# A change to a kernel

A Trainium2 kernel in raw Bass. Each change is traced through the code before it is run; then its result is given, and at the end why.

## The inputs

From the reference program:

~~~python
kernel_name = 'mk_conv_preact_d4_conv_nchw16_29c659'
~~~

The reference program's inputs, by name, type and shape:

~~~text
x: float32 [1, 16, 2048, 2048]
L0_conv_weights: float32 [15, 16, 16]
L0_conv_bias: float32 [15]
L1_conv_weights: float32 [15, 16, 16]
L1_conv_bias: float32 [15]
L2_conv_weights: float32 [15, 16, 16]
L2_conv_bias: float32 [15]
L3_conv_weights: float32 [15, 16, 16]
L3_conv_bias: float32 [15]
~~~

## The kernel

This version passes the check below. Parts that the changes do not touch are left out, as marked.

~~~python
from collections import namedtuple
from contextlib import ExitStack
import numpy as np
import concourse.bass as bass
from concourse import mybir
LAYERS = 4
CH = 16
BLK = 128
SUB = 8
GRP = BLK // SUB
CG = GRP // 4
GW = BLK + GRP
LOOK = 3
SLOTS = 4
ROWS = 6 * CH
FEATS = 5 * CH
EPS = 1e-5
U_, V_, E_, B_, P_, Q_ = (slice(CH * k, CH * k + CH) for k in range(6))
(D_DIA, D_GAM, D_TRACE, D_RHO, D_TOTAL, R_DIA, SWAP, R_GAM, SAME, S_DIA, S_GAM, ALL_TRACE, R_RHO, S_RHO,
 ALL_TOTAL) = range(15)
Step = namedtuple("Step", "t i j k kind tail slot par off group prev")
Step.__doc__ = """One mirrored pair of blocks (i, j) and (j, i).
t: its number; kind: 'diag' (i == j) or 'off'; k: (j - i) mod blocks; tail: the last steps, k = blocks / 2;
slot, par: load buffer and parity; off: off-diagonal steps before it; group: number of its column block j in order of use."""
def main_step(j, k, nb, prev=None):
    spj = nb // 2
    return Step(j * spj + k, (j + nb - k) % nb, j, k, "off" if k else "diag", False, k % SLOTS, k % 2,
                j * (spj - 1) + max(k - 1, 0), j, prev)
def tail_step(q, nb, prev=None):
    spj = nb // 2
    return Step(nb * spj + q, q + spj, q, spj, "off", True, q % SLOTS, q % 2, nb * (spj - 1) + q, nb + q, prev)
def walk(eng, nb, step):
    spj = nb // 2
    step(main_step(0, 0, nb))
    def column(j):
        for k in range(1, spj):
            step(main_step(j, k, nb, main_step(j, k - 1, nb)))
    column(0)
    step(main_step(1, 0, nb, main_step(0, spj - 1, nb)))
    with eng.Fori(1, nb - 1) as j:
        column(j)
        step(main_step(j + 1, 0, nb, main_step(j, spj - 1, nb)))
    column(nb - 1)
    for q in range(spj):
        step(tail_step(q, nb, tail_step(q - 1, nb) if q else main_step(nb - 1, spj - 1, nb)))
def ahead(s, nb):
    spj = nb // 2
    if s.tail:
        return tail_step(s.j + LOOK, nb) if s.j + LOOK < spj else None
    if s.k + LOOK < spj:
        return main_step(s.j, s.k + LOOK, nb)
    if isinstance(s.j, int) and s.j == nb - 1:
        return tail_step(s.k + LOOK - spj, nb)
    return main_step(s.j + 1, s.k + LOOK - spj, nb)
def constants(n):
    eye = np.eye
    ca = np.arange(BLK)
    sub = (ca[:, None] % SUB == np.arange(SUB)).astype(np.float32)
    chan = (ca[:, None] // SUB == np.arange(CH)).astype(np.float32)
# ... lines 60 to 64 left out
    part = np.arange(BLK)
    def gram_place(first):
        m = np.zeros((BLK, FEATS))
        m[:, first:first + CH] = chan / (4. * n * n)
        return m
    def channel_spread(first):
        m = np.zeros((FEATS, BLK))
        m[first:first + CH] = chan.T / 2
        return m
    pieces = {
        "ident": eye(BLK),
        "sub": sub,
        "half_chan": chan / 2,
        "mean": np.full((BLK, BLK), 1. / n),
        "gram_s": gram_place(3 * CH),
        "gram_t": gram_place(4 * CH),
        "feat_scale": np.broadcast_to(np.where(f < 3 * CH, 1. / n, -2. / n), (BLK, FEATS)),
        "blocks": ((f[:, None] // CH == f // CH) & (f >= 3 * CH)) | ((f[:, None] < 3 * CH) & (f < 3 * CH)),
        "energy": same_group * energy[r // CH],
# ... lines 84 to 102 left out
    pick_channel = np.tile(np.repeat(eye(CH), SUB, axis=1), (3, 1))
    pick_group = np.tile(np.repeat(eye(GRP), BLK, axis=1), (3, 1))
    return blob, where, pick_channel, pick_group
def build(nc, x, weights, biases, const_f32, const_channel, const_group, out, where):
    F32, BF16 = mybir.dt.float32, mybir.dt.bfloat16
    ALU, ACT, AX = mybir.AluOpType, mybir.ActivationFunctionType, mybir.AxisListType
    n = x.shape[2]
    nb = n // BLK
    spj = nb // 2
# ... lines 112 to 114 left out
    ds = bass.ds
# ... lines 116 to 120 left out
    with ctx:
        def sb(name, shape, dt=F32):
            return ctx.enter_context(nc.sbuf_tensor(name, shape, dt))
        def sem(name):
            return ctx.enter_context(nc.semaphore(name))
        TILE = CH * BLK
        xt = sb("xt", [BLK, SLOTS, TILE])
        yt = sb("yt", [BLK, SLOTS, TILE])
        st0 = sb("st0", [BLK, 2, GRP, GW])
        late = sb("late", [BLK, 6 * TILE])
        const = sb("const", [BLK, const_f32.shape[1]])
        both_slots = sb("both_slots", [BLK, max(2 * steps * CH, 2 * n)])
        row_slots = both_slots[:, 0:steps * CH]
        col_slots = both_slots[:, steps * CH:2 * steps * CH]
        shared = sb("shared", [BLK, 2, 4 * BLK])
        jsum, t_sb = shared[:, :, 0:nb * GRP], shared
        gram = sb("gram", [BLK, 2, BLK])
        dia = sb("dia", [BLK, nb, CH])
        lowrank = sb("lowrank", [112, 2, n], BF16)
        colterm = sb("colterm", [48, 2, n], BF16)
        moving = sb("moving", [112, 2 * 2 * GRP * BLK], BF16)
        wt = sb("wt", [CH, LAYERS, 15, CH])
        bias_sb = sb("bias_sb", [1, LAYERS, 15])
        beta = sb("beta", [1, LAYERS])
        brow = sb("brow", [1, LAYERS, ROWS])
        step_m = sb("step_m", [97, LAYERS, ROWS])
# ... lines 147 to 163 left out
        ones = sb("ones", [1, 256])
        st1 = late[:, 0:2 * GRP * GW].rearrange("p (s g w) -> p s g w", s=2, g=GRP)
        f1 = late[:, 0:nb * FEATS].rearrange("p (i f) -> p i f", f=FEATS)
        f1s = late[:, nb * FEATS:2 * nb * FEATS].rearrange("p (i f) -> p i f", f=FEATS)
        parts = late[0:112, 0:n].bitcast(BF16).rearrange("p (s n) -> p s n", s=2)
        at_b = 2 * GRP * GW
        wsize = LAYERS * 6 * ROWS
        place = [late[0:CH, at_b + m * wsize:at_b + (m + 1) * wsize].rearrange("p (l r o) -> p l r o", l=LAYERS, r=6)
                 for m in range(2)]
        spread = late[:, at_b:at_b + 2 * nb * GRP * SUB].rearrange("p (s v a) -> p s v a", s=2, a=SUB)
        terms = both_slots[0:112, 0:2 * n].rearrange("p (s n) -> p s n", s=2)
        at_c = at_b + 2 * wsize
        coef_d = late[0:FEATS, 3 * TILE:3 * TILE + SUB * BLK].rearrange("f (k c a) -> f k c a", k=SUB, c=CH)
        dterm = late[:, 5 * TILE:5 * TILE + n].rearrange("p (v a) -> p v a", a=SUB)
        masked = late[:, at_c:at_c + TILE]
        f2 = late[0:FEATS, 0:3 * n].rearrange("f (i a r g) -> f i a r g", a=SUB, r=3, g=GRP)
        wtmp = late[0:CH, at_c + TILE:at_c + TILE + 4 * LAYERS * CH].rearrange("p (k l o) -> p k l o", k=4, l=LAYERS)
        at_i = at_c + TILE + 4 * LAYERS * CH
        row_i, col_i = (late[:, at_i + m * nb * CH:at_i + (m + 1) * nb * CH].rearrange("p (i c) -> p i c", c=CH)
                        for m in range(2))
        gtmp = late[:, at_c:at_c + 2 * BLK].rearrange("p (k w) -> p k w", k=2)
        junk = [(shared[:, ch // 4, 256 + 64 * (ch % 4):320 + 64 * (ch % 4)] if ch < 8
                 else late[:, at_i + 64 * (ch - 8):at_i + 64 * (ch - 7)]).bitcast(BF16) for ch in range(CH)]
        st = [st0, st1]
        out_ij = [late[:, b * TILE:(b + 1) * TILE].rearrange("p (g b) -> p g b", g=GRP) for b in range(2)]
        out_ji = [late[:, (2 + b) * TILE:(3 + b) * TILE].rearrange("p (c a) -> p c a", c=CH) for b in range(2)]
        out_jit = late[:, 4 * TILE:5 * TILE].rearrange("p (q w) -> p q w", q=4)
        ps = ctx.enter_context(nc.psum_tensor("ps", [BLK, 8, 512], F32))
        def c(name):
            rows, at, width = where[name]
            return const[0:rows, at:at + width]
        ident, sub = c("ident"), c("sub")
        x_in = [sem(f"x_in{s}") for s in range(SLOTS)]
        y_in = [sem(f"y_in{s}") for s in range(SLOTS)]
        const_in, weights_in, lowrank_in = sem("const_in"), sem("weights_in"), sem("lowrank_in")
        onehot_set, zeroed = sem("onehot_set"), sem("zeroed")
        place_done, matrices_in, beta_done = sem("place_done"), sem("matrices_in"), sem("beta_done")
        yt_ready, yt_used, st_ready = sem("yt_ready"), sem("yt_used"), sem("st_ready")
        gram_step, gram_used = sem("gram_step"), sem("gram_used")
        rows_done, dia_masked, dia_done = sem("rows_done"), sem("dia_masked"), sem("dia_done")
        pool_own, dve_own = sem("pool_own"), sem("dve_own")
        rows_folded = sem("rows_folded")
        to_pe, from_pe = sem("to_pe"), sem("from_pe")
        f2_ready, f2_done, root_in, root_out = sem("f2_ready"), sem("f2_done"), sem("root_in"), sem("root_out")
        terms_ready = sem("terms_ready")
        terms_b, terms_a = sem("terms_b"), sem("terms_a")
        colterm_done, middle_done = sem("colterm_done"), sem("middle_done")
# ... lines 211 to 215 left out
        ji_stored = [sem(f"ji_stored{b}") for b in range(2)]
        def wait(eng, s, value):
            if not (isinstance(value, int) and value <= 0):
                eng.wait_ge(s, value)
        pass1_loads = steps // SLOTS
        def slot_turn(s):
            return s.t // SLOTS if isinstance(s.t, int) else s.j * (spj // SLOTS) + s.k // SLOTS
        def par_turn(s):
            return s.t // 2 if isinstance(s.t, int) else s.j * (spj // 2) + s.k // 2
        def ji_before(s):
            if s.tail:
                return nb * (spj // 2 - 1 + s.par) + s.j // 2
            return s.j * (spj // 2 - 1 + s.par) + (s.k - 1) // 2
        def gram_index(s):
            return nb * 2 + s.j if s.tail else 2 * s.j + (s.kind == "off")
        moved_sums = [row_slots[:, k * nb * GRP:(k + 1) * nb * GRP] for k in range(2)]
        block = ctx.enter_context(nc.Block())
        @block.sync
        def _(sp):
            sp.dma_start(const[:, :], const_f32).then_inc(const_in, 16)
            def held(v):
                if not isinstance(v, int):
                    sp.compute_val(v)
                return v
            def load1(s):
                sp.dma_start(yt[:, s.slot].rearrange("p (c b) -> p c b", c=CH),
                             x_rows[s.j, :, :, s.i, :]).then_inc(y_in[s.slot], 16)
                sp.dma_start(xt[:, s.slot].rearrange("p (c b) -> p c b", c=CH),
                             x_rows[s.i, :, :, s.j, :]).then_inc(x_in[s.slot], 16)
            def load2(s):
                sp.dma_start(yt[:, s.slot].rearrange("p (c b) -> p c b", c=CH),
                             x_rows[s.j, :, :, s.i, :]).then_inc(y_in[s.slot], 16)
                for a in range(SUB):
                    sp.dma_start(xt[a:BLK:SUB, s.slot].rearrange("p (g b) -> p g b", g=GRP),
                                 x_chan[:, s.i, a, :, s.j, :]).then_inc(x_in[s.slot], 16)
            first = [main_step(0, k, nb) for k in range(LOOK)]
            for s in first:
                load1(s)
            for layer in range(LAYERS):
                sp.dma_start(wt[:, layer], weights[layer].rearrange("k c o -> c k o")).then_inc(weights_in, 16)
                sp.dma_start(bias_sb[:, layer], biases[layer].rearrange("(z k) -> z k", z=1)).then_inc(weights_in, 16)
            sp.wait_ge(zeroed, 1)
            for p in range(2):
                for i in range(nb):
                    sp.dma_start(lowrank[0:48, p, i * BLK:(i + 1) * BLK], const_channel).then_inc(lowrank_in, 16)
                for q in range(2):
                    sp.dma_start(moving[64:112, (2 * p + q) * TILE:(2 * p + q + 1) * TILE],
                                 const_group).then_inc(lowrank_in, 16)
            def pass1(s):
                nxt = ahead(s, nb)
                if nxt:
                    nxt = nxt._replace(i=held(nxt.i), j=held(nxt.j))
                t, turned = held(s.t), held(2 * s.t)
                masked_count = held(s.prev.j + 1) if s.prev and s.prev.kind == "diag" else 0
                wait(sp, dia_masked, masked_count)
                wait(sp, st_ready, t)
                wait(sp, rows_done, t)
                wait(sp, yt_ready, turned)
                if nxt:
                    load1(nxt)
                else:
                    load2(first[s.t + LOOK - steps])
            walk(sp, nb, pass1)
            sp.wait_ge(place_done, 1)
            for m, dst in enumerate((step_m, step_mean)):
                for rb in range(6):
                    sp.dma_start(dst[rb * CH:(rb + 1) * CH], place[m][:, :, rb, :]).then_inc(matrices_in, 16)
            sp.wait_ge(beta_done, 1)
            sp.dma_start(step_mean[96:97], brow[:, :, :]).then_inc(matrices_in, 16)
            def store_ji(s):
                if s.kind == "off":
                    i, j = held(s.i), held(s.j)
                    wait(sp, ji_copied, held(4 * s.off + 4))
                    sp.dma_start(out_rows[j, :, :, i, :], out_ji[s.par]).then_inc(ji_stored[s.par], 16)
            def pass2(s):
                nxt = ahead(s, nb)
                if not s.prev:
                    sp.wait_ge(st_ready, steps)
                    sp.wait_ge(rows_done, steps)
                    sp.wait_ge(yt_ready, 2 * steps)
                if nxt:
                    nxt = nxt._replace(i=held(nxt.i), j=held(nxt.j))
                    wait(sp, yt2_used, held(4 * s.t))
                    load2(nxt)
                if s.prev:
                    store_ji(s.prev)
            walk(sp, nb, pass2)
            store_ji(tail_step(spj - 1, nb))
            for b in range(2):
                sp.wait_ge(ij_stored[b], 16 * SUB * steps // 2)
                sp.wait_ge(ji_stored[b], 16 * (nb * (spj // 2 - 1 + b) + spj // 2))
        @block.gpsimd
        def _(pool):
            own = [0]
            def link(ins):
                own[0] += 1
                ins.then_inc(pool_own, 1)
                pool.wait_ge(pool_own, own[0])
            pool.wait_ge(const_in, 16)
            for b in range(2):
                for k in range(2):
                    last = nc.gpsimd.tensor_copy(st[b][:, k, :, BLK:GW],
                                                 c("onehot").rearrange("p (g w) -> p g w", g=GRP))
            last.then_inc(onehot_set, 1)
            nc.gpsimd.memset(lowrank[:, :, :], 0.0)
            nc.gpsimd.memset(moving[:, :], 0.0).then_inc(zeroed, 1)
            def masked_diagonal(s):
                pool.wait_ge(x_in[s.slot], 16 * (slot_turn(s) + 1))
                wait(pool, dia_done, s.j)
                nc.gpsimd.tensor_tensor(masked.rearrange("p (c b) -> p c b", c=CH),
                                        xt[:, s.slot].rearrange("p (c b) -> p c b", c=CH),
                                        ident.unsqueeze(1).to_broadcast([BLK, CH, BLK]),
                                        ALU.mult).then_inc(dia_masked, 1)
            masked_diagonal(main_step(0, 0, nb))
            pool.wait_ge(weights_in, 16 * 2 * LAYERS)
            coefs, mean_coefs = place
            def w(k):
                return wt[:, :, k, :]
            def put(dst, a, b, op=ALU.add):
                link(nc.gpsimd.tensor_tensor(dst, a, b, op))
            def neg(dst, a):
                link(nc.gpsimd.tensor_scalar(dst, a, -1.0, None, ALU.mult))
            link(nc.gpsimd.memset(coefs, 0.0))
            link(nc.gpsimd.memset(mean_coefs, 0.0))
            UR, VR, ER, BR, PR, QR = range(6)
# ... lines 341 to 368 left out
            mb = mean_coefs
            def more(rb, cols, a, op=ALU.add):
                put(mb[:, :, rb, cols], mb[:, :, rb, cols], a, op)
            for rb, r, s_ in ((UR, R_RHO, S_RHO), (VR, R_GAM, S_GAM), (ER, R_DIA, S_DIA)):
# ... lines 373 to 385 left out
            link(nc.gpsimd.tensor_scalar(td, w(D_TOTAL), 1.0 / n, None, ALU.mult))
            more(ER, E_, td)
            own[0] += 1
            nc.gpsimd.tensor_tensor(mb[:, :, BR, E_], mb[:, :, BR, E_], td, ALU.subtract).then_inc(pool_own, 1)
            pool.wait_ge(pool_own, own[0])
            nc.gpsimd.memset(col[:, 7:8], 0.0).then_inc(place_done, 1)
            with pool.Fori(1, nb) as j:
                masked_diagonal(main_step(j, 0, nb))
            pool.wait_ge(rows_done, steps)
            slots = row_slots[:, 0:nb * spj * CH].rearrange("p (j k c) -> p j k c", j=nb, k=spj)
            tail = row_slots[:, nb * spj * CH:].rearrange("p (j c) -> p j c", c=CH)
            link(nc.gpsimd.tensor_copy(row_i, slots[:, :, 0]))
            for k in range(1, spj):
                nc.gpsimd.tensor_tensor(row_i[:, 0:nb - k], row_i[:, 0:nb - k], slots[:, k:nb, k], ALU.add)
                link(nc.gpsimd.tensor_tensor(row_i[:, nb - k:nb], row_i[:, nb - k:nb], slots[:, 0:k, k], ALU.add))
            nc.gpsimd.tensor_tensor(row_i[:, spj:nb], row_i[:, spj:nb], tail, ALU.add).then_inc(rows_folded, 1)
            pool.wait_ge(from_pe, 1)
            link(nc.gpsimd.memset(terms, 0.0))
            nc.gpsimd.memset(col[:, 6:7], 0.0).then_inc(terms_ready, 1)
            def store_ij(s):
                pool.wait_ge(out_done, 4 * s.t + 4)
                for a in range(SUB):
                    pool.dma_start(out_chan[:, s.i, a, :, s.j, :],
                                   out_ij[s.par][a:BLK:SUB]).then_inc(ij_stored[s.par], 16)
            walk(pool, nb, store_ij)
        @block.scalar
        def _(act):
            def row_sums(s):
                act.wait_ge(x_in[s.slot], 16 * (slot_turn(s) + 1))
                wait(act, rows_done, s.t)
                for ch in range(CH):
                    last = nc.scalar.activation(junk[ch], xt[:, s.slot, ch * BLK:(ch + 1) * BLK], ACT.Copy,
                                                accum_out=row_slots[:, ds(s.t * CH + ch, 1)])
                last.then_inc(rows_done, 1)
            walk(act, nb, row_sums)
            act.wait_ge(f2_ready, 1)
            for b in range(n // 512):
                for r in range(3):
                    last = nc.scalar.activation(f2[:, 4 * b:4 * b + 4, :, r].rearrange("f i a g -> f (i a) g"),
                                                ps[0:FEATS, 4 + b].rearrange("f (v g) -> f v g", g=GRP), ACT.Copy)
            last.then_inc(f2_done, 1)
            for layer in range(LAYERS):
                act.wait_ge(root_in, layer + 1)
                nc.scalar.activation(col[:, 4:5], col[:, 3:4], ACT.Sqrt).then_inc(root_out, 1)
            act.wait_ge(terms_ready, 1)
            for b in range(nb // 2):
                act.wait_ge(terms_b, b + 1)
                last = nc.scalar.activation(terms[0:48, :, b * 256:(b + 1) * 256],
                                            ps[0:48, b].rearrange("p (s n) -> p s n", s=2), ACT.Copy)
                last.then_inc(terms_a, 1)
            def column_terms(m, j):
                base = (m % 2) * (2 * TILE)
                for k in range(2):
                    last = nc.scalar.activation(
                        moving[0:48, ds(base + k * TILE, TILE)].rearrange("p (g b) -> p g b", g=GRP),
                        colterm[:, k, ds(j * BLK, BLK)].unsqueeze(1).to_broadcast([48, GRP, BLK]), ACT.Copy)
                last.then_inc(moving_ready, 1)
            def more_terms(s):
                if s.tail and 0 < s.j < spj - 1:
                    act.wait_ge(mix_ready, 4 * s.t)
                    column_terms(nb + s.j + 1, s.j + 1)
                elif s.tail and s.j == 0:
                    act.wait_ge(mix_ready, 4 * s.t)
                    column_terms(nb + 1, 1)
                elif s.k == 1 and not (isinstance(s.j, int) and s.j == 0):
                    act.wait_ge(mix_ready, 4 * spj * s.j)
                    if isinstance(s.j, int):
                        column_terms(nb, 0)
                    else:
                        column_terms(s.j + 1, s.j + 1)
            def copy_t(s, q):
                idx = 4 * s.t + q
                act.wait_ge(tmix_ready, idx + 1)
                wait(act, out_done, idx - 1)
                nc.scalar.activation(t_sb[:, q % 2], ps[:, 4 + q % 2], ACT.Copy).then_inc(t_copied, 1)
            def copy_ji(s, q):
                if s.kind == "diag":
                    return
                act.wait_ge(jit_turned, 4 * s.off + q + 1)
                wait(act, ji_stored[s.par], 16 * ji_before(s))
                nc.scalar.activation(
                    out_ji[s.par].rearrange("p c (a g) -> p g c a", g=GRP)[:, CG * q:CG * q + CG],
                    ps[:, 6 + q % 2].rearrange("p (g c a) -> p g c a", g=CG, c=CH), ACT.Copy).then_inc(ji_copied, 1)
            def pass2(s):
                for q in range(4):
                    if q or s.prev:
                        copy_t(s if q else s.prev, (q - 1) % 4)
                    if q == 3 or s.prev:
                        copy_ji(s if q == 3 else s.prev, (q - 3) % 4)
                    if q == 0:
                        more_terms(s)
# ... lines 477 to 487 left out
        def _(dve):
            own = [0]
            def link(ins):
                own[0] += 1
                ins.then_inc(dve_own, 1)
                dve.wait_ge(dve_own, own[0])
# ... lines 494 to 496 left out
            def form(s):
                dve.wait_ge(x_in[s.slot], 16 * (slot_turn(s) + 1))
                wait(dve, gram_step, s.t - 1)
                for h in range(2):
                    dve.wait_ge(yt_ready, 2 * s.t + h + 1)
# ... lines 502 to 508 left out
                    nc.vector.tensor_reduce(col_slots[:, ds(s.t * CH + 8 * h, 8)],
                                            ps[:, 2 * h:2 * h + 2].rearrange("p k (c b) -> p (k c) b", c=4),
                                            AX.X, ALU.add).then_inc(yt_used, 1)
            def take_gram(s):
                g = gram_index(s)
                dve.wait_ge(gram_step, s.t + 1)
                wait(dve, gram_used, g)
                bank = 4 + 2 * (s.par if s.tail else (s.kind == "off"))
                last = nc.vector.scalar_tensor_tensor(gram[:, :, :], ps[:, bank:bank + 2, 0:BLK],
                                                      1.0 if s.kind == "diag" else 2.0, gram[:, :, :],
                                                      ALU.mult, ALU.add)
                if s.kind == "off":
                    part = ps[:, bank:bank + 2, BLK:GW]
                    dst = jsum[:, :, ds(s.j * GRP, GRP)]
                    last = tt(dst, part, dst, ALU.add) if s.tail else nc.vector.tensor_copy(dst, part)
                last.then_inc(gram_used, 1)
            def ends_group(s):
                return s.kind == "diag" or s.tail or s.k == spj - 1
            def pass1(s):
                form(s)
                if s.prev and ends_group(s.prev):
                    take_gram(s.prev)
                if s.k == 2 and not s.tail:
                    dve.wait_ge(dia_masked, s.j + 1)
                    nc.vector.tensor_reduce(dia[:, ds(s.j, 1), :].rearrange("p i c -> p (i c)"),
                                            masked.rearrange("p (c b) -> p c b", c=CH),
                                            AX.X, ALU.add).then_inc(dia_done, 1)
            walk(dve, nb, pass1)
            dve.wait_ge(yt_used, 2 * steps)
            dve.wait_ge(rows_done, steps)
            slots = col_slots[:, 0:nb * spj * CH].rearrange("p (j k c) -> p j k c", j=nb, k=spj)
            tail = col_slots[:, nb * spj * CH:].rearrange("p (j c) -> p j c", c=CH)
            link(nc.vector.tensor_copy(col_i, slots[:, :, 0]))
            for k in range(1, spj):
                tt(col_i[:, 0:nb - k], col_i[:, 0:nb - k], slots[:, k:nb, k], ALU.add)
                link(tt(col_i[:, nb - k:nb], col_i[:, nb - k:nb], slots[:, 0:k, k], ALU.add))
            link(tt(col_i[:, spj:nb], col_i[:, spj:nb], tail, ALU.add))
# ... lines 546 to 548 left out
            nc.vector.tensor_copy(brow[:, :, 0:4 * CH],
                                  beta[:, :].unsqueeze(2).to_broadcast([1, LAYERS, 4 * CH])).then_inc(beta_done, 1)
            take_gram(tail_step(spj - 1, nb))
            dve.wait_ge(gram_used, groups)
            link(nc.vector.memset(rs[:, :, :], 0.0))
            link(nc.vector.memset(normed[:, :], 0.0))
            nc.vector.memset(normed[96:97, FEATS:FEATS + 1], 1.0)
            nc.vector.memset(ones[:, :], 1.0)
            nc.vector.memset(m80[:, :, :], 0.0)
            link(nc.vector.memset(mean_row[:, :], 0.0))
            dve.wait_ge(matrices_in, 16 * 13)
            dve.wait_ge(rows_folded, 1)
            width = nb * GRP
            for k, op in enumerate((ALU.subtract, ALU.add)):
                v = moved_sums[k]
                link(tt(v, jsum[:, 0], jsum[:, 1], op))
                last = tt(spread[:, k], v.unsqueeze(2).to_broadcast([BLK, width, SUB]),
                          sub.unsqueeze(1).to_broadcast([BLK, width, SUB]), ALU.mult)
            last.then_inc(to_pe, 1)
            for k in range(2):
                g3 = gtmp[:, k].rearrange("p (c a) -> p c a", c=CH)
                link(tt(g3, gram[:, k].rearrange("p (c a) -> p c a", c=CH),
                        sub.unsqueeze(1).to_broadcast([BLK, CH, SUB]), ALU.mult))
                link(nc.vector.tensor_reduce(rs[:, k, (3 + k) * CH:(4 + k) * CH], g3, AX.X, ALU.add))
            dve.wait_ge(from_pe, 1)
            for k, own_side in enumerate((row_i, col_i)):
                link(tt(f1[:, :, k * CH:(k + 1) * CH], own_side[:, :, :],
                        ps[:, k, 0:nb * CH].rearrange("p (i c) -> p i c", c=CH), ALU.add))
            link(nc.vector.tensor_scalar(f1[:, :, 0:2 * CH], f1[:, :, 0:2 * CH], 1.0 / n, None, ALU.mult))
            dve.wait_ge(dia_done, nb)
            nc.vector.tensor_copy(f1[:, :, 2 * CH:3 * CH], dia[:, :, :]).then_inc(to_pe, 1)
            dve.wait_ge(to_pe, 2)
            dve.wait_ge(from_pe, 2)
            link(nc.vector.tensor_copy(means[:, :], ps[:, 2, 0:3 * CH]))
# ... lines 583 to 592 left out
            tt(f1s, f1, c("feat_scale").unsqueeze(1).to_broadcast([BLK, nb, FEATS]),
               ALU.mult).then_inc(to_pe, 1)
            link(nc.vector.tensor_copy(state[:, 0:FEATS], c("state")))
            link(nc.vector.tensor_copy(state_t[:, :], c("state_t")))
            dve.wait_ge(from_pe, 3)
            link(nc.vector.tensor_copy(state[:, FEATS:], ps[0:ROWS, 0, 0:1]))
            link(nc.vector.tensor_copy(m_col[:, :], ps[0:FEATS, 0, 1:2]))
            tt(phi[:, :], ps[0:FEATS, 3, 0:FEATS], c("blocks"), ALU.mult).then_inc(to_pe, 1)
            pe_in, pe_out = 4, 3
            for layer in range(LAYERS):
# ... lines 603 to 605 left out
                link(tt(prod[:, :], state[:, 0:FEATS], ps[0:ROWS, 1, 0:FEATS], ALU.mult))
                nc.vector.tensor_reduce(col[:, 2:3], prod[:, :], AX.X, ALU.add).then_inc(to_pe, 1)
                dve.wait_ge(from_pe, pe_out + 2)
                nc.vector.tensor_scalar(col[:, 3:4], ps[0:ROWS, 2, 0:1], EPS, None, ALU.add).then_inc(root_in, 1)
                dve.wait_ge(root_out, layer + 1)
                link(nc.vector.reciprocal(col[:, 5:6], col[:, 4:5]))
# ... lines 612 to 639 left out
            for k in range(2):
                last = tt(kron[:, k], ps[:, k, 0:CH].unsqueeze(2).to_broadcast([BLK, CH, SUB]),
                          sub.unsqueeze(1).to_broadcast([BLK, CH, SUB]), ALU.mult)
            last.then_inc(to_pe, 1)
            dve.wait_ge(from_pe, pe_out + 2)
            tt(dterm, ps[:, 3, 0:width].unsqueeze(2).to_broadcast([BLK, width, SUB]),
               sub.unsqueeze(1).to_broadcast([BLK, width, SUB]), ALU.mult).then_inc(to_pe, 1)
            dve.wait_ge(terms_ready, 1)
            for b in range(nb // 2):
# ... lines 649 to 651 left out
            link(last)
            dve.wait_ge(terms_a, nb // 2)
            for keep in ("keep_mid", "keep_low"):
                link(nc.vector.tensor_copy(parts, terms))
                link(nc.vector.scalar_tensor_tensor(terms, parts, c(keep)[0:112], terms, ALU.mult, ALU.add))
            dve.wait_ge(lowrank_in, 16 * (2 * nb + 4))
            nc.vector.tensor_copy(colterm[:, :, :], terms[0:48]).then_inc(colterm_done, 1)
            nc.vector.tensor_copy(lowrank[64:112], terms[64:112]).then_inc(middle_done, 1)
            dve.wait_ge(middle_done, 1)
            dve.wait_ge(colterm_done, 1)
            def form2(s, q):
                idx = 4 * s.t + q
                if q == 0:
                    dve.wait_ge(x_in[s.slot], 16 * (pass1_loads + SUB * (slot_turn(s) + 1)))
                dve.wait_ge(yt2_ready, idx + 1)
                wait(dve, mix_ready, idx - 3)
                for k, op in enumerate((ALU.add, ALU.subtract)):
                    last = tt(st0[:, k, CG * q:CG * q + CG, 0:BLK],
                              xt[:, s.slot, q * 512:(q + 1) * 512].rearrange("p (g b) -> p g b", g=CG),
                              ps[:, q % 2].rearrange("p (g b) -> p g b", g=CG), op)
                last.then_inc(yt2_used, 1)
            def combine(s, q):
# ... lines 674 to 676 left out
                if q == 0:
                    wait(dve, ij_stored[s.par], 16 * SUB * par_turn(s))
                s_prod = ps[:, 2 + q % 2].rearrange("p (g b) -> p g b", g=CG)
                t_prod = t_sb[:, q % 2].rearrange("p (g b) -> p g b", g=CG)
                dst = out_ij[s.par][:, CG * q:CG * q + CG]
                first = tt(dst, s_prod, t_prod, ALU.add)
                if s.kind == "diag":
                    first.then_inc(diag_own, 1)
                    if q == 3:
                        wait(dve, jit_turned, 4 * s.off)
                    dve.wait_ge(diag_own, 4 * s.j + q + 1)
                    flat = late[:, s.par * TILE + CG * q * BLK:s.par * TILE + CG * (q + 1) * BLK]
# ... lines 689 to 698 left out
            def pass2(s):
                for q in range(4):
                    form2(s, q)
                    if q >= 2 or s.prev:
                        combine(s if q >= 2 else s.prev, (q - 2) % 4)
# ... lines 704 to 707 left out
        def _(pe):
            mm = nc.tensor.matmul
            pe.wait_ge(const_in, 16)
            def turn(s):
                pe.wait_ge(y_in[s.slot], 16 * (slot_turn(s) + 1))
                for h in range(2):
                    wait(pe, yt_used, 2 * s.t + h - 1)
                    for ch in range(8 * h, 8 * h + 8):
                        last = nc.tensor.transpose(ps[:, ch // 4, (ch % 4) * BLK:(ch % 4 + 1) * BLK],
                                                   yt[:, s.slot, ch * BLK:(ch + 1) * BLK], ident)
                    last.then_inc(yt_ready, 1)
            def grams(s):
                g = gram_index(s)
                opens = s.kind == "diag" or s.tail or s.k == 1
                closes = s.kind == "diag" or s.tail or s.k == spj - 1
                bank = 4 + 2 * (s.par if s.tail else (s.kind == "off"))
                pe.wait_ge(st_ready, s.t + 1)
                if opens and s.kind == "off":
                    pe.wait_ge(gram_used, g - 1)
                width = BLK if s.kind == "diag" else GW
                for k in range(2):
                    for grp in range(GRP):
                        last = mm(ps[:, bank + k, 0:width], st[s.par][:, k, grp, 0:BLK], st[s.par][:, k, grp, 0:width],
                                  start=opens and grp == 0, stop=closes and grp == GRP - 1)
                last.then_inc(gram_step, 1)
            def pass1(s):
                turn(s)
                if s.prev:
                    grams(s.prev)
            walk(pe, nb, pass1)
            grams(tail_step(spj - 1, nb))
            one = ones[0:1, 0:1]
            pe.wait_ge(gram_used, groups)
            pe.wait_ge(to_pe, 1)
            for k in range(2):
                for i in range(nb):
                    last = mm(ps[:, k, i * CH:(i + 1) * CH],
                              spread[:, k, i * GRP:(i + 1) * GRP].rearrange("p g a -> p (g a)"),
                              c("half_chan"), start=True, stop=True)
            last.then_inc(from_pe, 1)
            pe.wait_ge(to_pe, 2)
            for i in range(nb):
                last = mm(ps[:, 2, 0:3 * CH], c("mean"), f1[:, i, 0:3 * CH], start=i == 0, stop=i == nb - 1)
            last.then_inc(from_pe, 1)
            pe.wait_ge(to_pe, 3)
            mm(ps[0:ROWS, 0, 0:1], mean_row[:, :], one, start=True, stop=True)
            mm(ps[0:FEATS, 0, 1:2], m80[:, 0], one, start=True, stop=True)
# ... lines 755 to 758 left out
            mm(cov, c("gram_t"), rs[:, 1], start=False, stop=False)
            mm(cov, m80[:, 1], m80[:, 0], start=False, stop=True).then_inc(from_pe, 1)
            for i in range(nb):
                last = nc.tensor.transpose(ps[0:FEATS, 4 + i // 4, (i % 4) * BLK:(i % 4 + 1) * BLK], f1[:, i], ident)
            last.then_inc(f2_ready, 1)
            pe_in = 4
            for layer in range(LAYERS):
                pe.wait_ge(to_pe, pe_in)
                mm(ps[0:ROWS, 0, 0:1], c("centre"), state[:, FEATS:], start=True, stop=True)
                mm(ps[0:ROWS, 1, 0:FEATS], state_t[:, :], phi[:, :], start=True, stop=True).then_inc(from_pe, 1)
                pe.wait_ge(to_pe, pe_in + 1)
                mm(ps[0:ROWS, 2, 0:1], c("energy"), col[:, 2:3], start=True, stop=False)
                mm(ps[0:ROWS, 2, 0:1], c("energy_mean"), col[:, 1:2], start=False, stop=True).then_inc(from_pe, 1)
                pe.wait_ge(to_pe, pe_in + 2)
                mm(ps[0:ROWS, 3, 0:FEATS], step_m[0:ROWS, layer], normed[0:ROWS, 0:FEATS], start=True, stop=True)
                mm(ps[0:ROWS, 3, FEATS:FEATS + 1], step_mean[:, layer], normed[:, FEATS:], start=True, stop=True)
                mm(ps[0:1, 2, 256:256 + ROWS], normed[:, FEATS:], step_mean[:, layer], start=True, stop=True)
                mm(ps[0:FEATS, 0, 256:256 + ROWS], normed[0:ROWS, 0:FEATS], step_m[0:ROWS, layer],
                   start=True, stop=True).then_inc(from_pe, 1)
                pe_in += 3
            pe.wait_ge(to_pe, pe_in)
            mm(ps[:, 0, 0:CH], c("spread_p"), state_t[:, P_], start=True, stop=True)
            mm(ps[:, 1, 0:CH], c("spread_q"), state_t[:, Q_], start=True, stop=True)
# ... lines 782 to 805 left out
            def turn2(s, q):
                if q == 0:
                    pe.wait_ge(y_in[s.slot], 16 * (pass1_loads + slot_turn(s) + 1))
                wait(pe, yt2_used, 4 * s.t + q - 1)
                rows = yt[:, s.slot].rearrange("p (v g) -> p g v", g=GRP)
                for g in range(CG):
                    last = nc.tensor.transpose(ps[:, q % 2, g * BLK:(g + 1) * BLK], rows[:, CG * q + g], ident)
                last.then_inc(yt2_ready, 1)
            def mix(s, q):
                idx = 4 * s.t + q
                pe.wait_ge(yt2_used, idx + 1)
                pe.wait_ge(moving_ready, s.group + 1)
                wait(pe, out_done, idx - 1)
                base = (s.group % 2) * (2 * TILE)
                for k, done in ((1, tmix_ready), (0, mix_ready)):
                    dst = ps[:, 2 + 2 * k + q % 2]
                    mm(dst, lowrank[:, k, ds(s.i * BLK, BLK)], moving[:, ds(base + k * TILE + q * 512, 512)],
                       start=True, stop=False)
                    mm(dst, kron[:, k].rearrange("p c a -> p (c a)"), st0[:, k, CG * q:CG * q + CG, 0:BLK],
                       start=False, stop=True).then_inc(done, 1)
            def turn_back(s, q):
                if s.kind == "diag":
                    if q == 3:
                        wait(pe, ji_copied, 4 * s.off)
                    return
                pe.wait_ge(out_done, 4 * s.t + q + 1)
                if s.k > 1 or q > 1:
                    pe.wait_ge(ji_copied, 4 * s.off + q - 1)
                for g in range(CG):
                    last = nc.tensor.transpose(ps[:, 6 + q % 2, g * BLK:(g + 1) * BLK],
                                               out_jit[:, q, g * BLK:(g + 1) * BLK], ident)
                last.then_inc(jit_turned, 1)
            def pass2(s):
                for q in range(4):
                    turn2(s, q)
                    if q or s.prev:
                        mix(s if q else s.prev, (q - 1) % 4)
                    if q == 3 or s.prev:
                        turn_back(s if q == 3 else s.prev, (q - 3) % 4)
# ... lines 845 to 849 left out
def kernel(x, **inputs):
# ... lines 851 to 854 left out
    def dram(name, a):
        arrays[name] = a
        aps[name] = nc.dram_tensor(name, a.shape, mybir.dt.from_np(a.dtype), kind="ExternalInput").ap()
        return aps[name]
# ... lines 859 to 866 left out
    out = nc.dram_tensor("out", x.shape, mybir.dt.float32, kind="ExternalOutput").ap()
# ... lines 868 to 871 left out
~~~

## The check

Each version is built for the chip and then run in the instruction-level simulator with its race detector on. The run must end, and the outputs must be finite and agree with the reference within bounds. A version can fail by a data race, a semaphore race, a deadlock, NaN or inf, wrong values, a read of memory that it has not written, or a refusal by the build. The simulator fills memory that was never written with NaN and refuses most reads of bytes that still belong to an earlier tile.

## Change 1, to the kernel above

~~~diff
--- before.py
+++ after.py
@@ -74,7 +74,8 @@
     pieces = {
         "ident": eye(BLK),
         "sub": sub,
-        "half_chan": chan / 2,
+        "one": np.ones((BLK, 1)),
+        "chan": chan,
         "mean": np.full((BLK, BLK), 1. / n),
         "gram_s": gram_place(3 * CH),
         "gram_t": gram_place(4 * CH),
@@ -133,11 +134,14 @@
         row_slots = both_slots[:, 0:steps * CH]
         col_slots = both_slots[:, steps * CH:2 * steps * CH]
         shared = sb("shared", [BLK, 2, 4 * BLK])
-        jsum, t_sb = shared[:, :, 0:nb * GRP], shared
+        jsum, t_sb = shared[:, 0, 0:nb * GRP], shared
+        yrow = shared[:, 1, 0:nb * CH]
         gram = sb("gram", [BLK, 2, BLK])
         dia = sb("dia", [BLK, nb, CH])
         lowrank = sb("lowrank", [112, 2, n], BF16)
-        colterm = sb("colterm", [48, 2, n], BF16)
+        colbuf = sb("colbuf", [BLK, 2, max(n, TILE)], BF16)
+        colterm = colbuf[0:48, :, 0:n]
+        ysum = colbuf[:, :, 0:TILE].bitcast(F32).rearrange("p s w -> p (s w)")
         moving = sb("moving", [112, 2 * 2 * GRP * BLK], BF16)
         wt = sb("wt", [CH, LAYERS, 15, CH])
         bias_sb = sb("bias_sb", [1, LAYERS, 15])
@@ -170,7 +174,7 @@
         wsize = LAYERS * 6 * ROWS
         place = [late[0:CH, at_b + m * wsize:at_b + (m + 1) * wsize].rearrange("p (l r o) -> p l r o", l=LAYERS, r=6)
                  for m in range(2)]
-        spread = late[:, at_b:at_b + 2 * nb * GRP * SUB].rearrange("p (s v a) -> p s v a", s=2, a=SUB)
+        spread = late[:, at_b:at_b + nb * GRP * SUB].rearrange("p (v a) -> p v a", a=SUB)
         terms = both_slots[0:112, 0:2 * n].rearrange("p (s n) -> p s n", s=2)
         at_c = at_b + 2 * wsize
         coef_d = late[0:FEATS, 3 * TILE:3 * TILE + SUB * BLK].rearrange("f (k c a) -> f k c a", k=SUB, c=CH)
@@ -181,6 +185,8 @@
         at_i = at_c + TILE + 4 * LAYERS * CH
         row_i, col_i = (late[:, at_i + m * nb * CH:at_i + (m + 1) * nb * CH].rearrange("p (i c) -> p i c", c=CH)
                         for m in range(2))
+        at_y = at_i + max(2 * nb * CH, 8 * BLK // 2)
+        yrow_tail = late[:, at_y:at_y + spj * CH]
         gtmp = late[:, at_c:at_c + 2 * BLK].rearrange("p (k w) -> p k w", k=2)
         junk = [(shared[:, ch // 4, 256 + 64 * (ch % 4):320 + 64 * (ch % 4)] if ch < 8
                  else late[:, at_i + 64 * (ch - 8):at_i + 64 * (ch - 7)]).bitcast(BF16) for ch in range(CH)]
@@ -200,7 +206,8 @@
         place_done, matrices_in, beta_done = sem("place_done"), sem("matrices_in"), sem("beta_done")
         yt_ready, yt_used, st_ready = sem("yt_ready"), sem("yt_used"), sem("st_ready")
         gram_step, gram_used = sem("gram_step"), sem("gram_used")
-        rows_done, dia_masked, dia_done = sem("rows_done"), sem("dia_masked"), sem("dia_done")
+        rows_done, pool_read, dia_done = sem("rows_done"), sem("pool_read"), sem("dia_done")
+        yrows_done = sem("yrows_done")
         pool_own, dve_own = sem("pool_own"), sem("dve_own")
         rows_folded = sem("rows_folded")
         to_pe, from_pe = sem("to_pe"), sem("from_pe")
@@ -228,7 +235,6 @@
             return s.j * (spj // 2 - 1 + s.par) + (s.k - 1) // 2
         def gram_index(s):
             return nb * 2 + s.j if s.tail else 2 * s.j + (s.kind == "off")
-        moved_sums = [row_slots[:, k * nb * GRP:(k + 1) * nb * GRP] for k in range(2)]
         block = ctx.enter_context(nc.Block())
         @block.sync
         def _(sp):
@@ -266,8 +272,9 @@
                 if nxt:
                     nxt = nxt._replace(i=held(nxt.i), j=held(nxt.j))
                 t, turned = held(s.t), held(2 * s.t)
-                masked_count = held(s.prev.j + 1) if s.prev and s.prev.kind == "diag" else 0
-                wait(sp, dia_masked, masked_count)
+                wait(sp, pool_read, nb * spj if s.tail else t)
+                if s.tail:
+                    wait(sp, yrows_done, nb + s.j if s.j else 0)
                 wait(sp, st_ready, t)
                 wait(sp, rows_done, t)
                 wait(sp, yt_ready, turned)
@@ -313,9 +320,7 @@
                 pool.wait_ge(pool_own, own[0])
             pool.wait_ge(const_in, 16)
             for b in range(2):
-                for k in range(2):
-                    last = nc.gpsimd.tensor_copy(st[b][:, k, :, BLK:GW],
-                                                 c("onehot").rearrange("p (g w) -> p g w", g=GRP))
+                last = nc.gpsimd.tensor_copy(st[b][:, 0, :, BLK:GW], c("onehot").rearrange("p (g w) -> p g w", g=GRP))
             last.then_inc(onehot_set, 1)
             nc.gpsimd.memset(lowrank[:, :, :], 0.0)
             nc.gpsimd.memset(moving[:, :], 0.0).then_inc(zeroed, 1)
@@ -325,8 +330,23 @@
                 nc.gpsimd.tensor_tensor(masked.rearrange("p (c b) -> p c b", c=CH),
                                         xt[:, s.slot].rearrange("p (c b) -> p c b", c=CH),
                                         ident.unsqueeze(1).to_broadcast([BLK, CH, BLK]),
-                                        ALU.mult).then_inc(dia_masked, 1)
-            masked_diagonal(main_step(0, 0, nb))
+                                        ALU.mult).then_inc(pool_read, 1)
+            def add_mirrored(s):
+                pool.wait_ge(y_in[s.slot], 16 * (slot_turn(s) + 1))
+                pool.wait_ge(pool_read, s.t)
+                whole = yt[:, s.slot]
+                if s.k == 1:
+                    wait(pool, yrows_done, s.j)
+                    nc.gpsimd.tensor_tensor(ysum, whole, c("one").to_broadcast([BLK, TILE]),
+                                            ALU.mult).then_inc(pool_read, 1)
+                else:
+                    nc.gpsimd.tensor_tensor(ysum, ysum, whole, ALU.add).then_inc(pool_read, 1)
+            def pass1(s):
+                if s.kind == "diag":
+                    masked_diagonal(s)
+                elif not s.tail:
+                    add_mirrored(s)
+            walk(pool, nb, pass1)
             pool.wait_ge(weights_in, 16 * 2 * LAYERS)
             coefs, mean_coefs = place
             def w(k):
@@ -389,9 +409,8 @@
             nc.gpsimd.tensor_tensor(mb[:, :, BR, E_], mb[:, :, BR, E_], td, ALU.subtract).then_inc(pool_own, 1)
             pool.wait_ge(pool_own, own[0])
             nc.gpsimd.memset(col[:, 7:8], 0.0).then_inc(place_done, 1)
-            with pool.Fori(1, nb) as j:
-                masked_diagonal(main_step(j, 0, nb))
             pool.wait_ge(rows_done, steps)
+            pool.wait_ge(yrows_done, nb + spj)
             slots = row_slots[:, 0:nb * spj * CH].rearrange("p (j k c) -> p j k c", j=nb, k=spj)
             tail = row_slots[:, nb * spj * CH:].rearrange("p (j c) -> p j c", c=CH)
             link(nc.gpsimd.tensor_copy(row_i, slots[:, :, 0]))
@@ -413,10 +432,26 @@
             def row_sums(s):
                 act.wait_ge(x_in[s.slot], 16 * (slot_turn(s) + 1))
                 wait(act, rows_done, s.t)
+                if s.tail or s.k == 1:
+                    wait(act, yrows_done, nb + s.j if s.tail and s.j else nb - 1 if s.tail else s.j)
                 for ch in range(CH):
                     last = nc.scalar.activation(junk[ch], xt[:, s.slot, ch * BLK:(ch + 1) * BLK], ACT.Copy,
                                                 accum_out=row_slots[:, ds(s.t * CH + ch, 1)])
                 last.then_inc(rows_done, 1)
+                if s.prev and not s.prev.tail and (s.kind == "diag" or s.tail):
+                    act.wait_ge(rows_done, s.t + 1)
+                    act.wait_ge(pool_read, s.t if s.kind == "diag" else nb * spj)
+                    mirrored_sums(ysum, yrow, s.prev.j)
+                if s.tail:
+                    act.wait_ge(rows_done, s.t + 1)
+                    act.wait_ge(yrows_done, nb + s.j)
+                    act.wait_ge(y_in[s.slot], 16 * (slot_turn(s) + 1))
+                    mirrored_sums(yt[:, s.slot], yrow_tail, s.j)
+            def mirrored_sums(src, dst, j):
+                for ch in range(CH):
+                    last = nc.scalar.activation(junk[ch], src[:, ch * BLK:(ch + 1) * BLK], ACT.Copy,
+                                                accum_out=dst[:, ds(j * CH + ch, 1)])
+                last.then_inc(yrows_done, 1)
             walk(act, nb, row_sums)
             act.wait_ge(f2_ready, 1)
             for b in range(n // 512):
@@ -518,8 +553,8 @@
                                                       1.0 if s.kind == "diag" else 2.0, gram[:, :, :],
                                                       ALU.mult, ALU.add)
                 if s.kind == "off":
-                    part = ps[:, bank:bank + 2, BLK:GW]
-                    dst = jsum[:, :, ds(s.j * GRP, GRP)]
+                    part = ps[:, bank, BLK:GW]
+                    dst = jsum[:, ds(s.j * GRP, GRP)]
                     last = tt(dst, part, dst, ALU.add) if s.tail else nc.vector.tensor_copy(dst, part)
                 last.then_inc(gram_used, 1)
             def ends_group(s):
@@ -529,13 +564,14 @@
                 if s.prev and ends_group(s.prev):
                     take_gram(s.prev)
                 if s.k == 2 and not s.tail:
-                    dve.wait_ge(dia_masked, s.j + 1)
+                    dve.wait_ge(pool_read, s.j * spj + 1)
                     nc.vector.tensor_reduce(dia[:, ds(s.j, 1), :].rearrange("p i c -> p (i c)"),
                                             masked.rearrange("p (c b) -> p c b", c=CH),
                                             AX.X, ALU.add).then_inc(dia_done, 1)
             walk(dve, nb, pass1)
             dve.wait_ge(yt_used, 2 * steps)
             dve.wait_ge(rows_done, steps)
+            dve.wait_ge(yrows_done, nb + spj)
             slots = col_slots[:, 0:nb * spj * CH].rearrange("p (j k c) -> p j k c", j=nb, k=spj)
             tail = col_slots[:, nb * spj * CH:].rearrange("p (j c) -> p j c", c=CH)
             link(nc.vector.tensor_copy(col_i, slots[:, :, 0]))
@@ -557,23 +593,20 @@
             nc.vector.memset(m80[:, :, :], 0.0)
             link(nc.vector.memset(mean_row[:, :], 0.0))
             dve.wait_ge(matrices_in, 16 * 13)
-            dve.wait_ge(rows_folded, 1)
             width = nb * GRP
-            for k, op in enumerate((ALU.subtract, ALU.add)):
-                v = moved_sums[k]
-                link(tt(v, jsum[:, 0], jsum[:, 1], op))
-                last = tt(spread[:, k], v.unsqueeze(2).to_broadcast([BLK, width, SUB]),
-                          sub.unsqueeze(1).to_broadcast([BLK, width, SUB]), ALU.mult)
-            last.then_inc(to_pe, 1)
+            tt(spread, jsum.unsqueeze(2).to_broadcast([BLK, width, SUB]),
+               sub.unsqueeze(1).to_broadcast([BLK, width, SUB]), ALU.mult).then_inc(to_pe, 1)
+            link(tt(yrow[:, 0:spj * CH], yrow[:, 0:spj * CH], yrow_tail, ALU.add))
+            tt(col_i.rearrange("p i c -> p (i c)"), col_i.rearrange("p i c -> p (i c)"), yrow, ALU.subtract)
             for k in range(2):
                 g3 = gtmp[:, k].rearrange("p (c a) -> p c a", c=CH)
                 link(tt(g3, gram[:, k].rearrange("p (c a) -> p c a", c=CH),
                         sub.unsqueeze(1).to_broadcast([BLK, CH, SUB]), ALU.mult))
                 link(nc.vector.tensor_reduce(rs[:, k, (3 + k) * CH:(4 + k) * CH], g3, AX.X, ALU.add))
             dve.wait_ge(from_pe, 1)
-            for k, own_side in enumerate((row_i, col_i)):
-                link(tt(f1[:, :, k * CH:(k + 1) * CH], own_side[:, :, :],
-                        ps[:, k, 0:nb * CH].rearrange("p (i c) -> p i c", c=CH), ALU.add))
+            dve.wait_ge(rows_folded, 1)
+            tt(f1[:, :, 0:CH], row_i, yrow.rearrange("p (i c) -> p i c", c=CH), ALU.add)
+            link(tt(f1[:, :, CH:2 * CH], col_i, ps[:, 0, 0:nb * CH].rearrange("p (i c) -> p i c", c=CH), ALU.add))
             link(nc.vector.tensor_scalar(f1[:, :, 0:2 * CH], f1[:, :, 0:2 * CH], 1.0 / n, None, ALU.mult))
             dve.wait_ge(dia_done, nb)
             nc.vector.tensor_copy(f1[:, :, 2 * CH:3 * CH], dia[:, :, :]).then_inc(to_pe, 1)
@@ -655,7 +688,7 @@
                 link(nc.vector.tensor_copy(parts, terms))
                 link(nc.vector.scalar_tensor_tensor(terms, parts, c(keep)[0:112], terms, ALU.mult, ALU.add))
             dve.wait_ge(lowrank_in, 16 * (2 * nb + 4))
-            nc.vector.tensor_copy(colterm[:, :, :], terms[0:48]).then_inc(colterm_done, 1)
+            nc.vector.tensor_copy(colterm, terms[0:48]).then_inc(colterm_done, 1)
             nc.vector.tensor_copy(lowrank[64:112], terms[64:112]).then_inc(middle_done, 1)
             dve.wait_ge(middle_done, 1)
             dve.wait_ge(colterm_done, 1)
@@ -724,8 +757,8 @@
                 pe.wait_ge(st_ready, s.t + 1)
                 if opens and s.kind == "off":
                     pe.wait_ge(gram_used, g - 1)
-                width = BLK if s.kind == "diag" else GW
                 for k in range(2):
+                    width = BLK if s.kind == "diag" or k else GW
                     for grp in range(GRP):
                         last = mm(ps[:, bank + k, 0:width], st[s.par][:, k, grp, 0:BLK], st[s.par][:, k, grp, 0:width],
                                   start=opens and grp == 0, stop=closes and grp == GRP - 1)
@@ -739,11 +772,9 @@
             one = ones[0:1, 0:1]
             pe.wait_ge(gram_used, groups)
             pe.wait_ge(to_pe, 1)
-            for k in range(2):
-                for i in range(nb):
-                    last = mm(ps[:, k, i * CH:(i + 1) * CH],
-                              spread[:, k, i * GRP:(i + 1) * GRP].rearrange("p g a -> p (g a)"),
-                              c("half_chan"), start=True, stop=True)
+            for i in range(nb):
+                last = mm(ps[:, 0, i * CH:(i + 1) * CH], spread[:, i * GRP:(i + 1) * GRP].rearrange("p g a -> p (g a)"),
+                          c("chan"), start=True, stop=True)
             last.then_inc(from_pe, 1)
             pe.wait_ge(to_pe, 2)
             for i in range(nb):
~~~

### Trace

1. Hunks in order.
- `half_chan` becomes `one` [128,1] and `chan`.
- `jsum` shrinks to `shared[:,0]`, and `yrow` takes `shared[:,1]`. `colbuf` holds both `colterm` and `ysum`. `spread` loses its k dim. `yrow_tail` is placed in `late` at `at_y`.
- `dia_masked` becomes `pool_read`, and `yrows_done` is added. `moved_sums` is removed.
- SP waits on the new counters. The onehot copy covers k=0 only.
- Pool walks all of pass 1 and adds `yt` into `ysum`. ACT reduces `ysum` into `yrow`, and the tail `yt` tiles into `yrow_tail`.
- DVE takes one jsum half, waits on the new counters and rebuilds f1. The `rows_folded` wait moves later.
- PE uses width BLK for k=1 and one spread loop into bank 0.

2. Algebra. Does the one-sided sum give the same f1? The old rows term was (jsum0-jsum1)/2 and the columns term (jsum0+jsum1)/2. With st[0] a sum and st[1] a difference, the rows term is the row sum of `yt` over row block j, which `yrow` now forms directly. The columns term is jsum0 - yrow. New rows are row_i + yrow. New columns are `col_i - yrow` plus ps through the unhalved `chan`. Off-diagonal k=1..spj-1 enter through `ysum`, and the tail enters through `yrow[:, 0:spj*CH] += yrow_tail`. jsum covers the same steps, including the tail's add at `s.j`. The two agree. The lines of `form` that write st are left out; the old signs support this reading.

3. Space. `spj // SLOTS` suggests nb=8, n=1024, spj=4, steps=36. at_b=4608, wsize=2304, at_c=9216, at_i=9216+2048+256=11520. at_y=11520+max(256,512)=12032, ending at 12096 of 12288. Junk ends at 12032, so `yrow_tail` does not overlap it. In `shared`, yrow occupies 0:128 and junk 256:512. `colbuf` grows from 4096 to 8192 bytes per partition, and the printed buffers sum to roughly 175 KiB, well under 208. `ysum` is 2 x 1024 fp32 words and contiguous, because the inner extent equals TILE.

4. Pool counting. Each non-tail step increments `pool_read` once, so the count is t before step t. `pool.wait_ge(pool_read, s.t)` orders each `ysum` add behind the previous one. First trip: t=0 writes masked, and t=1 (k=1, j=0) skips the yrows wait and writes `ysum` as whole x 1, so nothing unwritten is read. For j=1, t=4 waits dia_done 1. t=5 waits yrows_done 1, meaning column 0 was reduced. The last count is 32 = nb*spj.

5. ACT. At (1,0), prev=(0,3): ACT waits rows_done 5 and pool_read 4, then reduces `ysum` into yrow column 0, giving yrows_done=1. At k=1 of column 1 it waits yrows_done 1, so junk reuse is ordered. At tail 0 it waits nb-1=7, then pool_read 32, and reduces column 7, giving 8. It then waits 8 and y_in, and reduces `yt`, giving 9. Tail 1 waits nb+1=9. The final count is 12 = nb+spj, the value Pool and DVE wait for.

6. Cyclic wait? ACT at column j's diagonal waits for Pool steps below t. Pool step t (diagonal) needs DVE's dia of column j-1, and step t+1 needs ACT's reduction. SP loads t+3 after pool_read reaches t. Every edge points to an earlier step, so there is no cycle.

7. Reload of `yt`. SP at step t refills the slot of t-1. `wait(sp, pool_read, t)` covers main steps. For tails, `yrows_done >= nb + s.j` means tail j-1 is reduced. At t=33 the load2 into slot 0 follows yrows_done 9, which closes tail 0.

8. Pass 2's first load2 targets slot 3, last read by ACT's reduction of tail 3. The `if not s.prev` block waits only for st_ready, rows_done and yt_ready, none of which covers that reduction, and `yt2_used` 0 is skipped. Is it unordered? Before pass 2, SP executes `sp.wait_ge(beta_done, 1)`. DVE issues beta_done's copy after the added `dve.wait_ge(yrows_done, nb + spj)`. The reduction is therefore ordered before the load. The same chain keeps y_in[3] from being incremented under ACT's wait.

9. masked. DVE waits `pool_read >= s.j*spj + 1`, exactly the diagonal's increment, and Pool's next write waits dia_done. Pool's coefficients now come after the walk. SP needs place_done only after its own walk, so nothing in pass 1 depends on them.

10. Onehot and gram. st[.][:,1,:,BLK:GW] is never written now. PE's `width = BLK if s.kind == "diag" or k else GW` never reads it for k=1. Of the columns BLK:GW, take_gram reads only `ps[:, bank, BLK:GW]`, which k=0 wrote.

11. DVE tail. `yrow` is updated under link and then subtracted from col_i. The col_i write is unlinked, but the later linked gtmp operations on the same queue complete before f1 reads it; the row folding relies on the same pairing. The early `rows_folded` wait guarded moved_sums, which overwrote row_slots; that write is gone. row_i is now read after the moved wait. spread overwrites place after matrices_in 208. Of PSUM banks 0 and 1, which fed f1 before, bank 0 alone feeds it now.

12. The removed wait had another effect. Pool's last fold, `row_i[:, spj:nb] += tail`, reads row_slots unlinked. Next Pool waits from_pe 1 and memsets `terms` over row_slots. Formerly from_pe 1 followed to_pe 1, which followed rows_folded, so the read had finished. Now from_pe 1 may arrive without it. Is this a race? It is a write after read on one engine. The Trainium skill (GPSIMD reference) gives each core its own 16 partitions, and it starts instruction N+1 only after its share of N. Both instructions use each partition through the same core, and the warning concerns partitions another core wrote. The read thus precedes the overwrite in each core. This order rests on the engine rather than on a semaphore, so it is the thinnest spot. DVE's col_slots reads precede to_pe 1 through links.

13. Operands. The Pool additions are SBUF-only fp32 tensor_tensor operations. `c("one")` is a [128,1] broadcast over 2048, with const_in already waited. ACT reads fp32 `ysum`. `colterm` is written after all `ysum` reads, since yrows_done 12 comes first. Other uses of `half_chan` in left-out lines cannot be seen.

14. Weighing. No count, address or ordering fails on the printed lines. The riskiest new accesses are ACT's read of tail 3's `yt`, closed by the DVE yrows_done wait ahead of beta_done, and Pool's memset over row_slots, ordered only within each core. If anything fails, the race detector objecting to the latter is likeliest. The forecast is a pass.

Verdict before the run: it passes the check (chance of passing: 74 in 100).

### Result

The version failed with a data race.

~~~text
RaceCondition: Single-core race (core 0)
WRITE(both_slots) without proper synchronization with prior op READ(both_slots) which is Pool instruction #215, but this WRITE is only synchronized with Pool instructions through #214.
Prior Instruction I-1599 :  PL TensorTensor wait:S[pool_own]>=68 out=[dt.float32@late_set+11648:[[12288, 128], [1, 128]]] in=[dt.float32@late_set+11648:[[12288, 128], [1, 128]], dt.float32@both_slots_set+2048:[[4352, 128], [1, 128]]] op=AluOpType.add  update:S[rows_folded]++1
Current Instruction I-1601 :  PL Memset wait:S[from_pe]>=1 out=[dt.float32@both_slots_set:[[4352, 112], [1, 4096]]] mode=Const constant=0  update:S[pool_own]++1
~~~

## Trying a fix

Step 12 found this pair: I-1599, Pool #215, is the tail fold reading both_slots, and memset I-1601 overwrites it, synchronized only through #214. Taking DVE's rows_folded wait off the from_pe path exposed it. Pool needs its own wait for rows_folded, which keeps the moved wait.

~~~diff
--- before.py
+++ after.py
@@ -419,4 +419,5 @@
                 link(nc.gpsimd.tensor_tensor(row_i[:, nb - k:nb], row_i[:, nb - k:nb], slots[:, 0:k, k], ALU.add))
             nc.gpsimd.tensor_tensor(row_i[:, spj:nb], row_i[:, spj:nb], tail, ALU.add).then_inc(rows_folded, 1)
+            pool.wait_ge(rows_folded, 1)
             pool.wait_ge(from_pe, 1)
             link(nc.gpsimd.memset(terms, 0.0))
~~~

The tail fold increments rows_folded once on completion, so Pool's wait for 1 orders its read before the memset. The fold needs nothing issued after that wait, so no cycle arises, and DVE's later wait for the same count still holds. No space changes. The remaining risk is a second fault behind this one, such as an ordering in the later phases or a left-out line; the printed waits show none, so a pass is likely. Chance of passing: 90 in 100.

The patched version passed the check.

The run confirms the cause and the patch; the patched version was not run on a chip. The patch cures the fault for the check: the memset now waits for the fold's own increment. Nothing of the change is given up, since no Pool work stands between fold and wait. Putting DVE's `dve.wait_ge(rows_folded, 1)` back ahead of `to_pe` would also serve, but would give up the later wait.

## Why change 1 failed

The deciding rule comes from the message: Pool program order alone does not order the read and the write. Before the change, DVE waited for `rows_folded` ahead of `to_pe`, and PE's first `from_pe` follows `to_pe`. The Trainium skill's GPSIMD reference says that a core starts the next instruction after finishing its share. Both operands start at partition 0, so each word that the fold read and the memset overwrites is overwritten by the same core that read it.

On a chip. Only the checker objects to this; by the code and the pages no harm to the result on a chip follows (not run).

The trace in hindsight. Step 12 found the exact pair and the lost chain, then closed it with "The read thus precedes the overwrite in each core." That argument concerns the chip. It was assumed that the race detector credits per-core order. The code argued otherwise: Pool's dependent operations go through `link`, which waits on its own semaphore, and this fold never had such a wait of its own; once the `rows_folded` wait moved on DVE, the chain that stood in for it was gone too. The step should have ended as the finding. Step 14's "No count, address or ordering fails on the printed lines" is false for the same reason.

Step 3's nb, n, spj and steps, and most of the sizes taken from them, are also false; `at_y` is 12032 either way. The message's row width 4352 is 2 * 136 * 16, so steps=136, nb=16, spj=8 and n=2048. Then `colbuf` does not grow from `colterm`: both take 8192 bytes per partition. `yrow` fills 0:256, and `yrow_tail` ends at 12160 of 12288. The printed buffers come to about 193 KiB per partition without `const`, not 175, so "well under 208" was not shown, though the build accepted the kernel. The final counts are `pool_read` 128 and `yrows_done` 24, not 32 and 12. In step 8 the tile concerned is tail 7. In step 7 tail 1 is t=129, where SP issues `load1` of tail 4 after `yrows_done` 17; the load2 into slot 0 comes at t=133, after `yrows_done` 21. The counts of steps 4 and 5 shift likewise: column 1 opens at t=8 with prev=(0,7), and ACT there waits for `rows_done` 9 and `pool_read` 8. Those checks keep their conclusions, and the patched version passed with these lines unchanged.

To carry over. When a wait moves later on one engine, list every other engine that relied on it through a semaphore chain. Where the same Pool queue then overwrites what its previous instruction read, look for a semaphore wait or an explicit drain between them, since for this race detector Pool program order alone does not order the read and the write.
